# A change to a kernel

A Trainium2 kernel in raw Bass. Each change is traced through the code before it is run; then its result is given, and at the end why.

## The inputs

From the reference program:

~~~python
kernel_name = 'mk_adaln_d2_jaxref_r8_8c1278'
~~~

The reference program's inputs, by name, type and shape:

~~~text
L0_attn_x: float32 [8, 256, 128]
L0_attn_W_dkv: float32 [128, 32]
L0_attn_W_uk: float32 [32, 512]
L0_attn_W_uv: float32 [32, 512]
L0_attn_W_dq: float32 [128, 64]
L0_attn_W_uq: float32 [64, 512]
L0_attn_W_qr: float32 [64, 256]
L0_attn_W_kr: float32 [128, 32]
L0_attn_W_out: float32 [512, 128]
L0_attn_idx_wq: float32 [128, 256]
L0_attn_idx_wk: float32 [128, 64]
L0_attn_idx_w: float32 [4]
L0_attn_raw_delta: float32 [16]
L0_ffn_wqkv: float32 [2, 128, 1536]
L0_ffn_q_scale: float32 [2, 64]
L0_ffn_k_scale: float32 [2, 64]
L0_ffn_wo: float32 [2, 512, 128]
L0_ffn_ln_g: float32 [2, 128]
L0_ffn_ln_b: float32 [2, 128]
L0_ffn_w1: float32 [2, 128, 682]
L0_ffn_b1: float32 [2, 682]
L0_ffn_w2: float32 [2, 341, 128]
L0_ffn_b2: float32 [2, 128]
L0_c: float32 [8, 128]
L0_wmod: float32 [128, 768]
L1_attn_W_qkv: float32 [384, 128]
L1_attn_b_qkv: float32 [384]
L1_attn_W_out: float32 [128, 128]
L1_attn_b_out: float32 [128]
L1_ffn_gate_w: float32 [16, 128]
L1_ffn_expert_bias: float32 [16]
L1_ffn_w_gate: float32 [16, 128, 128]
L1_ffn_w_up: float32 [16, 128, 128]
L1_ffn_w_down: float32 [16, 128, 128]
L1_ffn_shared_gate_w: float32 [128, 128]
L1_ffn_shared_up_w: float32 [128, 128]
L1_ffn_shared_down_w: float32 [128, 128]
L1_c: float32 [8, 128]
L1_wmod: float32 [128, 768]
~~~

## The kernel

This version passes the check below. Parts that the changes do not touch are left out, as marked.

~~~python
import math
from contextlib import ExitStack
import numpy as np
import concourse.bass as bass
from concourse import mybir
F32 = mybir.dt.float32
BF16 = mybir.dt.bfloat16
U32 = mybir.dt.uint32
ALU = mybir.AluOpType
ACT = mybir.ActivationFunctionType
AX = mybir.AxisListType
P = 128
B, L, D = 8, 256, 128
NB = 2
PASSES = B // NB
NT = NB * L // P
W = NB * L
H, DH, DR, DC, DQ = 8, 64, 32, 32, 64
IH = 4
LW, RANKS = 64, 32
GT = L - LW
GP = 4
NG = GT // GP
GF = DC + 2 * DR
WIN = 64
HID = 341
SETUP = ("weights_loaded", "cols_set", "setup_exp", "c_act_ready", "delta_ready", "delta_sin", "mod_mm", "absorb_mm",
         "setup_done", "dve_setup_step", "act_setup_step")
HC = [128, 128, 85]
E1, TOPK = 16, 8
H1, D1 = 16, 8
WMAX = 192
EXCLUDED, FORWARD, TAKEN = -3.0e38, -1.0e30, -3.4e38
MASKED = -1.0e30
SCALE_A = float(DH + DR) ** -0.5
SCALE_1 = 1.0 / math.sqrt(D1)
ROUTE = 2.826
LN_AND_EXP = "natural_log_exp_and_others"
LN_SHIFT = 65536.0
def shape_constants():
# ... lines 41 to 49 left out
    rank = np.arange(LW, LW + RANKS).astype(f)[None, :] * np.tile(theta, 2)[:, None]
# ... lines 51 to 83 left out
    def __init__(self, eng, sem):
        self.eng, self.sem, self.n = eng, sem, 0
    def mark(self, ins):
        ins.then_inc(self.sem, 1)
        self.n += 1
        return self.n
    def wait(self, n=None):
        self.eng.wait_ge(self.sem, self.n if n is None else n)
    def link(self, ins):
        self.mark(ins)
        self.wait()
def program(nc, A, out, idx_scratch, score_scratch):
    ctx = ExitStack()
    with ctx:
        def sb(name, shape, dt=F32):
            return ctx.enter_context(nc.sbuf_tensor(name, shape, dt))
        done = ctx.enter_context(nc.semaphore("pass_done"))
        go = {n: ctx.enter_context(nc.semaphore("go_" + n)) for n in ("sp", "act", "dve", "pe")}
        sems = {}
        def sig(name):
            if name not in sems:
                sems[name] = ctx.enter_context(nc.semaphore(name))
            return sems[name]
        SAf = sb("SAf", [P, 4096])
        loads = []
        def weight(name, shape, src=None):
            t = sb("w_" + name, shape)
            loads.append((t[tuple(slice(None) for _ in shape)], A[name] if src is None else src))
            return t
        ident = weight("ident", [P, P])
# ... lines 114 to 118 left out
        source = weight("source", [P, 2])
# ... lines 120 to 125 left out
        idx_w = sb("idx_w", [P, IH])
# ... lines 127 to 154 left out
        big = sb("big", [P, 2048])
# ... lines 156 to 178 left out
        ropeC = sb("ropeC", [P, 6, DR])
        ropeS = sb("ropeS", [P, 6, DR])
# ... lines 181 to 199 left out
        ka = sb("ka", [P, NT, 2, DC + DR])
        kaT = sb("kaT", [P, W])
        kv_part = [sb(n, [P, NT, GF], BF16) for n in ("kv_hi", "kv_mid", "kv_lo")]
        kv_rem = SAf[:, 0:2 * NT * GF].rearrange("p (s k n) -> p s k n", s=2, k=NT)
        xc, sq, rstd = big[:, 0:W], big[:, W:2 * W], big[:, 2 * W:3 * W]
        irel = big[:, 0:2 * IH * WMAX].rearrange("p (s h n) -> p s h n", s=2, h=IH)
        qa = sb("qa", [P, H, DC + DR])
        qb = sb("qb", [P, H, GF])
        queries = sb("queries", [P, 4 * W + NB * GT * H])
        qaT = queries[:, 0:4 * W].rearrange("p (i n) -> p i n", i=4)
        qbT = queries[0:GF, 4 * W:].rearrange("p (b t h) -> p b t h", b=NB, h=H)
# ... lines 211 to 213 left out
        topi = sb("topi", [P, NT, RANKS], U32)
        topb = sb("topb", [P, NT, RANKS], BF16)
        kto = sb("kto", [P, 4096])
        q_abs, q_mu, q_c, q_s = (kto[:, 256 * i:256 * i + 256] for i in range(4))
        hot0 = kto[:, 0:3072].bitcast(BF16)
        oTa = kto[:, 3072:4096].rearrange("p (i n) -> p i n", i=2)
        kT = kto[:, 0:2048].rearrange("p (i n) -> p i n", i=4)
# ... lines 221 to 223 left out
        hot1 = big[:, 0:LW * RANKS // 2].bitcast(BF16)
        wide = sb("wide", [P, GT * RANKS])
        gath = wide[0:GF, :]
        idxb = wide[:, 3072:6144].bitcast(BF16)
        og = wide[0:DC, 0:GT * H].rearrange("p (t h) -> p t h", h=H)
        qiT = wide[:, 0:1024].rearrange("p (i n) -> p i n", i=2)
        kiT = wide[:, 1024:1536]
# ... lines 231 to 236 left out
        PT = sb("PT", [P, 4, 512])
# ... lines 238 to 247 left out
        ps = ctx.enter_context(nc.psum_tensor("ps", [P, 8, 512], F32))
        def pass_end(eng, name):
            eng.drain().then_inc(done, 1)
            eng.wait_ge(go[name], 1)
            eng.sem_clear(go[name])
        def cols(k):
            return slice(P * k, P * k + P)
        def bcols(b):
            return slice(L * b, L * b + L)
        def keys(T):
            return P if T == 0 else WMAX
        def key_cols(b, T):
            return slice(L * b, L * b + P) if T == 0 else slice(L * b + LW, L * b + L)
        def SA(T, width):
            return SAf[:, 2048 * T:2048 * T + H * width].rearrange("p (h n) -> p h n", h=H)
        def bc(ap, axis, n):
            v = ap.unsqueeze(axis)
            shape = list(v.shape)
            shape[axis] = n
            return v.broadcast_to(shape)
        ls1, rl1 = (t[:, 0:8, :].rearrange("p u h -> p (u h)") for t in (ls, rl))
        def probs1(u):
            return SAf[:, 1024 * (u % 4):1024 * (u % 4) + 1024].rearrange("p (e n) -> p e n", e=4)
        def turned_copy1(eng, u, which, done_):
            z = 2 * u + which
            eng.wait_ge(sig("l1_turned"), z + 1)
            if u >= 2:
                eng.wait_ge(sig("l1_pv"), u - 1)
            if which == 0:
                ins = eng.activation(PT[:, z % 4, :], ps[:, 4 + z % 3, :], ACT.Copy)
            else:
                ins = eng.tensor_copy(PT[:, z % 4, :], ps[:, 4 + z % 3, :])
            ins.then_inc(sig(done_), 1)
        SCORE_BANKS = {0: [(0, (0, 2, 4, 6)), (1, (1, 3, 5, 7))],
# ... lines 282 to 284 left out
        UNITS = {0: [(0, 0), (4, 0)], 1: [(0, 0), (0, 1), (4, 0), (4, 1)]}
        UNITS_BEFORE = [0, 2, 6, 8]
        block = ctx.enter_context(nc.Block())
        @block.sync
        def _(sp):
            for dst, src in loads:
                sp.dma_start(dst, src).then_inc(sig("weights_loaded"), 16)
            for dst, src in rows:
                n = dst.shape[-1] if len(dst.shape) == 2 else dst.shape[1] * dst.shape[2]
                flat = dst[:, :] if len(dst.shape) == 2 else dst[:, :, :].rearrange("p a n -> p (a n)")
                sp.dma_start(flat, src.to_broadcast([P, n])).then_inc(sig("weights_loaded"), 16)
            with sp.Fori(0, PASSES) as it:
                src = A["x"][bass.ds(NB * it, NB), :, :].rearrange("b (t p) d -> p (b t) d", p=P)
                sp.dma_start(x_tok[:, :, :], src).then_inc(sig("x_loaded"), 16)
                for b in range(NB):
                    sp.wait_ge(sig("top_ready"), 2 * b + 2)
                    first = LW * RANKS
                    sp.dma_start(idx_scratch[b, 0:first].rearrange("(p r) -> p r", r=RANKS),
                                 topb[LW:P, 2 * b, :]).then_inc(sig("idx_saved"), 16)
                    sp.dma_start(idx_scratch[b, first:].rearrange("(p r) -> p r", r=RANKS),
                                 topb[:, 2 * b + 1, :]).then_inc(sig("idx_saved"), 16)
                def spread(b):
                    sp.wait_ge(sig("idx_saved"), 32 * NB)
                    if b > 0:
                        sp.wait_ge(sig("gscore_mm"), 3 * b)
                        sp.wait_ge(sig("gathT_mm"), 3 * b)
                    sp.dma_start(idxb, idx_scratch[b:b + 1, :].to_broadcast([P, GT * RANKS]))\
                      .then_inc(sig("idx_spread"), 16)
                spread(0)
                for b in range(NB):
                    for n in range(3):
                        sp.wait_ge(sig("gsc_ready"), 3 * b + n + 1)
                        to = score_scratch[b, n, :].rearrange("(m q c) -> q m c", q=4, c=512)
                        sp.dma_start(to, gsc[:, n, :]).then_inc(sig("gsc_saved"), 16)
                    if b + 1 < NB:
                        spread(b + 1)
                    for n in range(3):
                        sp.wait_ge(sig("gsc_saved"), 48 * (b + 1))
                        T, p0 = (0, LW) if n == 0 else (1, LW * (n - 1))
                        if n == 0 and b > 0:
                            sp.wait_ge(sig("pt_mm"), 6 * b)
                            sp.wait_ge(sig("xg_loaded"), 192 * b)
                        dst = SA(T, keys(T) + RANKS)
                        for t in range(GP):
                            own = score_scratch[b, n, :].rearrange("(t h g u r) -> t u g h r", t=GP, h=H, g=16, u=GP)
                            sp.dma_start(dst[p0 + t:p0 + LW:GP, :, keys(T):], own[t, t])\
                              .then_inc(sig(f"gsc_back{T}"), 16)
                    for T in range(2):
                        sp.wait_ge(sig("att_prob"), 2 * b + T + 1)
                        for n in ([0] if T == 0 else [1, 2]):
                            p0 = LW if n == 0 else LW * (n - 1)
                            for t in range(GP):
                                sp.dma_start(xg[:, n, RANKS * t:RANKS * t + RANKS],
                                             SA(T, keys(T) + RANKS)[p0 + t:p0 + LW:GP, :, keys(T):])\
                                  .then_inc(sig("xg_loaded"), 16)
                sp.wait_ge(sig("a_out"), 2 * NB)
                for i in range(3):
                    sp.dma_start(experts[:, i, :, :], A["experts"][:, i, :, :]).then_inc(sig("experts_loaded"), 16)
                sp.wait_ge(sig("y_ready"), 1)
                dst = out[bass.ds(NB * it, NB), :, :].rearrange("b (t p) d -> p (b t) d", p=P)
                sp.dma_start(dst, y_tok[:, :, :]).then_inc(sig("y_stored"), 16)
                sp.wait_ge(sig("y_stored"), 16)
                pass_end(sp, "sp")
        @block.vector
        def _(dve):
# ... lines 350 to 405 left out
            with dve.Fori(0, PASSES) as it:
                st = Steps(dve, sig("dve_step"))
                st.link(dve.tensor_copy(mod[:, :, :], modT[:, :, bass.ds(NB * it, NB)]))
                def layernorm(n, src, modulate, nout):
                    dve.wait_ge(sig("ln_mean"), n + 1)
                    dve.tensor_tensor(xc, src, ps[:, 0, :], ALU.subtract).then_inc(sig("ln_centered"), 1)
                    dve.wait_ge(sig("ln_centered"), n + 1)
                    dve.wait_ge(sig("ln_rstd"), n + 1)
                    st.link(dve.tensor_tensor(xc, xc, rstd, ALU.mult))
                    modulate()
                def by_batch(c, s, dst):
                    def go_():
                        for b in range(NB):
                            dve.tensor_scalar(dst[:, bcols(b)], xc[:, bcols(b)], mod[:, c, b:b + 1], mod[:, s, b:b + 1],
                                              ALU.mult, ALU.add).then_inc(sig("ln_out"), 1)
                    return go_
                def tile_max(a, T, width, factor):
                    st.link(dve.tensor_reduce(mx[:, a % 4, :], SA(T, width)[:, :, :], AX.X, ALU.max))
                    if factor is None:
                        ins = dve.tensor_scalar(nb[:, a % 4, :], mx[:, a % 4, :], -SCALE_A, None, ALU.mult)
                    else:
                        ins = dve.scalar_tensor_tensor(nb[:, a % 4, :], mx[:, a % 4, :], -1.0, factor, ALU.mult, ALU.mult)
                    ins.then_inc(sig("att_bias"), 1)
# ... lines 429 to 439 left out
                def tile_norm(a, T, width):
                    dve.wait_ge(sig("att_exp"), a + 1)
                    st.link(dve.reciprocal(rl[:, a % 4, :], ls[:, a % 4, :]))
                    v = SA(T, width)[:, :, :]
                    dve.tensor_tensor(v, v, bc(rl[:, a % 4, :], 2, width), ALU.mult).then_inc(sig("att_prob"), 1)
                def tile_pt(a, T):
                    for u in range(len(UNITS[T])):
                        if u % 2:
                            dve.wait_ge(sig("pt_mm"), 12 * (a // 4) + UNITS_BEFORE[a % 4] + u + 1)
                            rows_ = P if UNITS[T][u][1] == 0 else LW
                            dve.tensor_copy(PT[0:rows_, u, :], ps[0:rows_, 4 + u % 3, :]).then_inc(sig("pt_dve"), 1)
# ... lines 451 to 474 left out
                for k in range(NT):
# ... lines 476 to 479 left out
                    iv = iscore[:, b, off:off + width]
                    dve.wait_ge(sig("irel"), 2 * k + 2)
                    for h in range(IH):
                        add = mask_i[:, off:off + n] if h == 0 else iv[:, 0:n]
                        st.link(dve.scalar_tensor_tensor(iv[:, 0:n], irel[:, k % 2, h, 0:n], idx_w[:, h:h + 1], add,
                                                         ALU.mult, ALU.add))
                    if T == 0:
                        st.link(dve.tensor_copy(iv[:, n:width], mask_i[:, n:width]))
                    for r in range(0, RANKS, 8):
                        st.link(dve.max(top8[:, k, r:r + 8], iv))
                        st.link(dve.max_index(topi[:, k, r:r + 8], top8[:, k, r:r + 8], iv))
                        st.link(dve.match_replace(iv, top8[:, k, r:r + 8], iv, TAKEN))
                    dve.tensor_copy(topb[:, k, :], topi[:, k, :]).then_inc(sig("top_ready"), 1)
                v8 = lambda ap: ap.rearrange("p (h n) -> p h n", h=H)
                for k in range(NT):
                    T = k % 2
                    raw = ps[:, 5 + k % 2, 0:H * DR]
                    dve.wait_ge(sig("q2_log"), k + 1)
                    st.link(dve.scalar_tensor_tensor(q_mu, raw, 0.0, q_abs, ALU.max, ALU.add))
                    if k > 0:
                        dve.wait_ge(sig("q_turned"), k)
                    for s, dsts in ((0, (qa[:, :, DC:],)), (1, (qb[:, :, DC:2 * DC], qb[:, :, 2 * DC:]))):
                        C, Sn = ropeC[:, 2 * s + T, :], ropeS[:, 2 * s + T, :]
                        st.mark(dve.tensor_tensor(v8(q_c), v8(q_mu), bc(C, 1, H), ALU.mult))
                        st.mark(dve.tensor_tensor(v8(q_s)[:, :, 0:16], v8(q_mu)[:, :, 16:32], bc(Sn[:, 0:16], 1, H), ALU.mult))
                        st.link(dve.tensor_tensor(v8(q_s)[:, :, 16:32], v8(q_mu)[:, :, 0:16], bc(Sn[:, 16:32], 1, H), ALU.mult))
                        for dst in dsts:
                            dve.tensor_tensor(dst, v8(q_c), v8(q_s), ALU.add).then_inc(sig("q_ready"), 1)
                        dve.wait_ge(sig("q_ready"), 3 * k + (1, 3)[s])
                    dve.wait_ge(sig("q_turned"), k + 1)
                    t0, t1, p0 = (0, LW, LW) if T == 0 else (LW, GT, 0)
                    for i in range(2):
                        src = ps[0:GF, 3 + i, :].rearrange("p (h t) -> p t h", h=4)[:, p0:P, :]
                        dve.tensor_copy(qbT[:, k // 2, t0:t1, 4 * i:4 * i + 4], src).then_inc(sig("qb_copied"), 1)
                for b in range(NB):
                    dve.wait_ge(sig("idx_spread"), 16 * (b + 1))
                    if b > 0:
                        dve.wait_ge(sig("gather_mm"), 12 * b)
                    dve.tensor_scalar(hot0[:, :], idxb, source[:, 0:1], None, ALU.is_equal).then_inc(sig("hot_ready"), 1)
                    dve.tensor_scalar(hot1[:, :], idxb[:, 2 * LW * RANKS:], source[:, 1:2], None, ALU.is_equal)\
                       .then_inc(sig("hot_ready"), 1)
                    dve.wait_ge(sig("hot_ready"), 2 * b + 2)
                    if b > 0:
                        dve.wait_ge(sig("gscore_mm"), 3 * b)
                        dve.wait_ge(sig("gathT_mm"), 3 * b)
                    for g in range(12):
                        dve.wait_ge(sig("gather_mm"), 12 * b + g + 1)
                        dve.tensor_tensor(gath[:, 512 * g:512 * g + 512].rearrange("p (t r) -> p t r", r=RANKS),
                                          ps[0:GF, 2 + g % 2, :].rearrange("p (t r) -> p t r", r=RANKS),
                                          bc(rank_tab[:, :], 1, 16), ALU.mult).then_inc(sig("gath_evac"), 1)
                for b in range(NB):
                    if b > 0:
# ... lines 532 to 554 left out
                def shift(n):
                    v = fT[:, :].rearrange("p (b t) -> p b t", b=NB)
                    dve.tensor_copy(sh[0:64, :, :], v[0:64, :, :]).then_inc(sig("shifted"), 1)
                    dve.tensor_copy(sh[64:P, :, 1:L], v[64:P, :, 0:L - 1]).then_inc(sig("shifted"), 1)
                    dve.wait_ge(sig("shifted"), 2 * n + 2)
                for l in range(2):
                    shift(2 * l)
                    for k in range(NT):
                        T = k % 2
# ... lines 564 to 605 left out
                    def affine():
                        dve.tensor_scalar(hT[:, :], xc, ln_gb[:, l, 0:1], ln_gb[:, l, 1:2], ALU.mult, ALU.add)\
                           .then_inc(sig("ln_out"), 1)
# ... lines 609 to 683 left out
        def _(act):
# ... lines 685 to 695 left out
            with act.Fori(0, PASSES) as it:
# ... lines 697 to 700 left out
                def layernorm(n):
                    act.wait_ge(sig("ln_centered"), n + 1)
                    act.activation(sq, xc, ACT.Square).then_inc(sig("ln_squared"), 1)
                    act.wait_ge(sig("ln_var"), n + 1)
                    st.link(act.activation(rstd, ps[:, 1, :], ACT.Ln, bias=eps_col[:, :]))
                    act.activation(rstd, rstd, ACT.Exp, scale=-0.5).then_inc(sig("ln_rstd"), 1)
                def tile_exp(a, T, width, scale):
                    act.wait_ge(sig("att_bias"), a + 1)
                    for h in range(H):
                        v = SA(T, width)[:, h, :]
                        ins = act.activation(v, v, ACT.Exp, bias=nb[:, a % 4, h:h + 1],
                                             scale=SCALE_A if scale is None else scale[:, h:h + 1],
                                             accum_out=ls[:, a % 4, h:h + 1])
                    ins.then_inc(sig("att_exp"), 1)
                def tile_pt(a, T):
                    for u in range(0, len(UNITS[T]), 2):
                        act.wait_ge(sig("pt_mm"), 12 * (a // 4) + UNITS_BEFORE[a % 4] + u + 1)
                        act.activation(PT[:, u, :], ps[:, 4 + u % 3, :], ACT.Copy).then_inc(sig("pt_act"), 1)
                def tile_out(a, dst):
                    act.wait_ge(sig("att_pv"), a + 1)
                    n = dst.shape[1]
                    act.activation(dst[:, :, cols(a % 4)], ps[:, 7, 0:n * P].rearrange("p (i n) -> p i n", i=n), ACT.Copy)\
                       .then_inc(sig("o_copied"), 1)
# ... lines 724 to 727 left out
                act.wait_ge(sig("a_proj"), 4)
                act.activation(cqT[:, :], ps[0:DQ, 2, :], ACT.Copy).then_inc(sig("a_copied"), 1)
                act.wait_ge(sig("kv_proj"), 1)
                kvp = ps[:, 6, 0:NT * (DC + DR)].rearrange("p (k n) -> p k n", k=NT)
                act.activation(kr_abs[:, :, :], kvp[:, :, DC:], ACT.Abs).then_inc(sig("kr_abs"), 1)
                act.wait_ge(sig("kr_abs"), 1)
                st.link(act.activation(kr_abs[:, :, :], kr_abs[:, :, :], ACT.Exp, scale=-1.0))
                act.activation(kr_abs[:, :, :], kr_abs[:, :, :], ACT.Ln, bias=one_col[:, :]).then_inc(sig("kr_log"), 1)
                for k in range(NT):
                    n = LW if k % 2 == 0 else WMAX
                    act.wait_ge(sig("iscore_mm"), k + 1)
                    if k >= 2:
                        act.wait_ge(sig("top_ready"), k - 1)
                    for j in range(2):
                        act.activation(irel[:, k % 2, j:j + 3:2, 0:n],
                                       ps[:, 2 + 2 * (k % 2) + j, 0:2 * n].rearrange("p (h n) -> p h n", h=2),
                                       ACT.Relu).then_inc(sig("irel"), 1)
                act.wait_ge(sig("kaT_turned"), 1)
                act.activation(kaT[:, :], ps[:, 7, :], ACT.Copy).then_inc(sig("ka_copied"), 1)
                for k in range(NT):
                    act.wait_ge(sig("q2_mm"), k + 1)
                    if k > 0:
                        act.wait_ge(sig("q_ready"), 3 * k)
                    st.link(act.activation(q_abs, ps[:, 5 + k % 2, 0:H * DR], ACT.Abs))
                    st.link(act.activation(q_abs, q_abs, ACT.Exp, scale=-1.0))
                    act.activation(q_abs, q_abs, ACT.Ln, bias=one_col[:, :]).then_inc(sig("q2_log"), 1)
                    if k > 0:
                        act.wait_ge(sig("q_turned"), k)
                    lat = ps[:, k % 2, 0:256].rearrange("p (h n) -> p h n", h=H)
                    act.activation(qa[:, :, 0:DC], lat, ACT.Copy).then_inc(sig("q_latent"), 1)
                    act.activation(qb[:, :, 0:DC], lat, ACT.Copy).then_inc(sig("q_latent"), 1)
                    act.wait_ge(sig("q_turned"), k + 1)
                    act.activation(qaT[:, :, cols(k)], ps[:, 2, :].rearrange("p (i n) -> p i n", i=4), ACT.Copy)\
                       .then_inc(sig("qa_copied"), 1)
                for b in range(NB):
                    if b > 0:
                        act.wait_ge(sig("gsc_saved"), 48 * b)
                    for n in range(3):
                        act.wait_ge(sig("gathT_mm"), 3 * b + n + 1)
                        act.activation(gathT[:, b, 16 * n:16 * n + 16, :],
                                       ps[:, n % 2, :].rearrange("p (j c) -> p j c", c=DC), ACT.Copy)\
                           .then_inc(sig("gathT_ready"), 1)
                        act.wait_ge(sig("gscore_mm"), 3 * b + n + 1)
                        act.activation(gsc[:, n, :], ps[:, 5 + n, :], ACT.Copy).then_inc(sig("gsc_ready"), 1)
                for b in range(NB):
                    for T in range(2):
# ... lines 774 to 790 left out
                    def values(b, c):
                        act.wait_ge(sig("v_mm"), 6 * l + 3 * b + c + 1)
                        r = LW if c == 2 else P
                        act.activation(vt[0:r, b, c, :], ps[0:r, 4 + c % 2, :], ACT.Copy).then_inc(sig("v_copied"), 1)
                    def squares(k):
                        m = NT * l + k
                        act.wait_ge(sig("qk_mm"), m + 1)
                        if k >= 2:
                            act.wait_ge(sig("ssq_ready"), m - 1)
                        act.activation(SAf[:, 1024 * (k % 2):1024 * (k % 2) + 1024]
                                       .rearrange("p (s n) -> p s n", s=2),
                                       ps[:, 2 * (k % 2):2 * (k % 2) + 2, :], ACT.Square).then_inc(sig("qk_squared"), 1)
# ... lines 803 to 879 left out
        def _(pe):
# ... lines 881 to 901 left out
            with pe.Fori(0, PASSES) as it:
# ... lines 903 to 906 left out
                def layernorm(n, src):
                    mm(ps[:, 0, :], mean_mat[:, :], src, start=True, stop=True).then_inc(sig("ln_mean"), 1)
                    pe.wait_ge(sig("ln_squared"), n + 1)
                    mm(ps[:, 1, :], mean_mat[:, :], sq, start=True, stop=True).then_inc(sig("ln_var"), 1)
                def tile_scores(a, T, kk):
                    b, k = (a % 4) // 2, a % 4
                    n = keys(T)
                    for bank, heads in SCORE_BANKS[T]:
                        for j, h in enumerate(heads):
                            r = slice(DH * (h % 2), DH * (h % 2) + DH)
                            last = mm(ps[:, bank, n * j:n * j + n], qaT[r, h // 2, cols(k)], kk(r, h, key_cols(b, T)),
                                      start=True, stop=True)
                    last.then_inc(sig("att_mm"), 1)
                def tile_pt(a, T, width):
                    for u, (h0, c) in enumerate(UNITS[T]):
                        first, n = (0, P) if c == 0 else (P, LW)
                        if u == 3:
                            pe.wait_ge(sig("pt_act"), pt_act(a) + 1)
                        for i in range(4):
                            last = pe.transpose(ps[0:n, 4 + u % 3, P * i:P * i + P],
                                                SA(T, width)[:, h0 + i, first:first + n], ident[:, :])
                        last.then_inc(sig("pt_mm"), 1)
                def pt_act(a):
                    return 6 * (a // 4) + UNITS_BEFORE[a % 4] // 2
# ... lines 931 to 962 left out
                for k in range(NT):
                    b, T = k // 2, k % 2
                    n = LW if T == 0 else WMAX
                    if k >= 2:
                        pe.wait_ge(sig("irel"), 2 * k - 2)
                    for h in (0, 2, 1, 3):
                        r = slice(DH * (h % 2), DH * (h % 2) + DH)
# ... lines 970 to 974 left out
                    last = pe.transpose(ps[:, 7, cols(k)], ka[:, k, :, :].rearrange("p s n -> p (s n)"), ident[:, :])
                last.then_inc(sig("kaT_turned"), 1)
                pe.wait_ge(sig("irel"), 2 * NT)
                for k in range(NT):
                    if k >= 2:
                        pe.wait_ge(sig("q_ready"), 3 * k - 3)
                        pe.wait_ge(sig("q_latent"), 2 * k - 2)
                    mm(ps[:, k % 2, 0:H * DC], cqT[:, cols(k)], w_q2[:, 0:H * DC], start=True, stop=True)
                    mm(ps[:, 5 + k % 2, 0:H * DR], cqT[:, cols(k)], w_q2[:, H * DC:], start=True, stop=True)\
                      .then_inc(sig("q2_mm"), 1)
                    pe.wait_ge(sig("q_ready"), 3 * k + 3)
                    pe.wait_ge(sig("q_latent"), 2 * k + 2)
                    if k > 0:
                        pe.wait_ge(sig("qa_copied"), k)
                        pe.wait_ge(sig("qb_copied"), 2 * k)
                    for i in range(4):
                        pe.transpose(ps[:, 2, P * i:P * i + P], qa[:, 2 * i:2 * i + 2, :].rearrange("p h n -> p (h n)"),
                                     ident[:, :])
                    for h in range(H):
                        last = pe.transpose(ps[0:GF, 3 + h // 4, P * (h % 4):P * (h % 4) + P], qb[:, h, :], ident[:, :])
                    last.then_inc(sig("q_turned"), 1)
                pe.wait_ge(sig("kv_split"), 5)
                pe.wait_ge(sig("qa_copied"), NT)
                pe.wait_ge(sig("qb_copied"), 2 * NT)
                for b in range(NB):
                    pe.wait_ge(sig("hot_ready"), 2 * b + 2)
                    for g in range(12):
                        if 12 * b + g >= 2:
# ... lines 1003 to 1010 left out
                    for n in range(3):
                        pe.wait_ge(sig("gath_evac"), 12 * b + 4 * n + 4)
                        if b > 0:
                            pe.wait_ge(sig("gsc_ready"), 3 * (b - 1) + n + 1)
                        for q in range(4):
                            for blk in range(4):
                                t = 64 * n + 16 * q + 4 * blk
                                last = mm(ps[32 * q:32 * q + 32, 5 + n, P * blk:P * blk + P],
                                          qbT[:, b, t:t + GP, :].rearrange("p t h -> p (t h)"),
                                          gath[:, RANKS * t:RANKS * t + P], start=True, stop=True)
                        last.then_inc(sig("gscore_mm"), 1)
                        if 3 * b + n >= 2:
                            pe.wait_ge(sig("gathT_ready"), 3 * b + n - 1)
                        for j in range(16):
                            c0 = P * (16 * n + j)
                            last = pe.transpose(ps[:, n % 2, DC * j:DC * j + DC], gath[0:DC, c0:c0 + P], ident[0:DC, 0:DC])
                        last.then_inc(sig("gathT_mm"), 1)
                pe.wait_ge(sig("gathT_ready"), 6)
                pe.wait_ge(sig("ka_copied"), 1)
# ... lines 1030 to 1071 left out
                    def values(b, c):
                        n = 6 * l + 3 * b + c
                        if n > 0:
                            pe.wait_ge(sig("v_copied"), n)
                        first, m = ((0, P), (LW, P), (L - LW, LW))[c]
                        mm(ps[0:m, 4 + c % 2, :], sh[:, b, first:first + m], wqkv[:, l, 1024:], start=True, stop=True)\
                          .then_inc(sig("v_mm"), 1)
                    def queries_keys(k):
                        m = NT * l + k
                        if k >= 2:
                            pe.wait_ge(sig("qk_ready"), m - 1)
                            pe.wait_ge(sig("qk_squared"), m - 1)
                        x = sh[:, k // 2, P * (k % 2):P * (k % 2) + P]
                        bank = 2 * (k % 2)
                        mm(ps[:, bank, :], x, wqkv[:, l, 0:512], start=True, stop=True)
                        mm(ps[:, bank + 1, :], x, wqkv[:, l, 512:1024], start=True, stop=True).then_inc(sig("qk_mm"), 1)
# ... lines 1088 to 1108 left out
                    def scores0(a, T):
                        k, n = a % 4, keys(T)
                        for h in range(H):
                            bank, j = (h // 4, h % 4) if T == 0 else (h // 2, h % 2)
                            last = mm(ps[:, bank, n * j:n * j + n], q_half[:, h // 2, h % 2, cols(k)],
                                      kT[:, h // 2, key_cols(k // 2, T)], start=True, stop=True)
                        last.then_inc(sig("att_mm"), 1)
                    def values0(a, T):
                        b = (a % 4) // 2
                        tile_pv(a, T, DH, lambda h, c: vt[0:(P if c == 0 else LW), b, T + c, DH * h:DH * h + DH])
# ... lines 1119 to 1157 left out
                def scores1(u):
                    k = u // 4
                    pe.wait_ge(sig("q_own"), u + 1)
                    if u >= 2:
                        pe.wait_ge(sig("l1_exp"), u - 1)
                    for e in range(4):
                        last = mm(ps[:, 2 * (u % 2) + e // 2, L * (e % 2):L * (e % 2) + L], q_own[:, u % 4, e, :],
                                  k1T[:, bcols(k // 2)], start=True, stop=True)
                    last.then_inc(sig("l1_mm"), 1)
                def turn1(u):
                    pe.wait_ge(sig("l1_exp"), u + 1)
                    for z in (2 * u, 2 * u + 1):
                        if z >= 3:
                            pe.wait_ge(sig("l1_pt_act" if (z - 3) % 2 == 0 else "l1_pt_dve"), (z - 3) // 2 + 1)
                        for i in range(4):
                            e, c = 2 * (z % 2) + i // 2, i % 2
                            last = pe.transpose(ps[:, 4 + z % 3, P * i:P * i + P], probs1(u)[:, e, P * c:P * c + P], ident[:, :])
                        last.then_inc(sig("l1_turned"), 1)
                def values1(u):
                    k, g = u // 4, u % 4
                    pe.wait_ge(sig("l1_pt_act"), u + 1)
                    pe.wait_ge(sig("l1_pt_dve"), u + 1)
                    for e in range(4):
                        for c in range(2):
                            z, i = 2 * u + e // 2, 2 * (e % 2) + c
                            last = mm(ps[32 * g:32 * g + 32, 7, cols(k)], v_own[:, 2 * (k // 2) + c, g, e, :],
                                      PT[:, z % 4, P * i:P * i + P], start=(e == 0 and c == 0), stop=(e == 3 and c == 1))
                    last.then_inc(sig("l1_pv"), 1)
# ... lines 1186 to 1208 left out
                def expert_in(e):
                    s = e % 2
                    if e >= 2:
                        pe.wait_ge(sig("e_silu"), e - 1)
                    mm(ps[:, s, :], experts[:, 0, e, :], hT[:, :], start=True, stop=True).then_inc(sig("e_gate"), 1)
                    if e >= 2:
                        pe.wait_ge(sig("e_hidden"), e - 1)
                    mm(ps[:, 2 + s, :], experts[:, 1, e, :], hT[:, :], start=True, stop=True).then_inc(sig("e_up"), 1)
                def expert_weight(e):
                    if e < E1:
                        mm(ps[:, 4 + e % 2, :], bc(ident[0:E1, e], 1, P), combT[:, :], start=True, stop=True)\
                          .then_inc(sig("e_comb"), 1)
# ... lines 1221 to 1243 left out
        def _(pool):
            pool.wait_ge(sig("setup_done"), 1)
            with pool.Fori(0, PASSES) as it:
                pool.memset(pdiag[:, :, :, :], 0.0).then_inc(sig("pdiag_zero"), 1)
                pool.wait_ge(sig("kvsrc_ready"), 1)
                hi, mid, lo = kv_part
                pool.tensor_copy(hi[:, :, :], kvsrc[:, :, :]).then_inc(sig("kv_split"), 1)
                pool.wait_ge(sig("kv_split"), 1)
                pool.tensor_tensor(kv_rem[:, 0, :, :], kvsrc[:, :, :], hi[:, :, :], ALU.subtract).then_inc(sig("kv_split"), 1)
                pool.wait_ge(sig("kv_split"), 2)
                pool.tensor_copy(mid[:, :, :], kv_rem[:, 0, :, :]).then_inc(sig("kv_split"), 1)
                pool.wait_ge(sig("kv_split"), 3)
                pool.tensor_tensor(kv_rem[:, 1, :, :], kv_rem[:, 0, :, :], mid[:, :, :], ALU.subtract)\
                    .then_inc(sig("kv_split"), 1)
                pool.wait_ge(sig("kv_split"), 4)
                pool.tensor_copy(lo[:, :, :], kv_rem[:, 1, :, :]).then_inc(sig("kv_split"), 1)
                pool.wait_ge(sig("a_out"), 2 * NB)
                pool.memset(q_half[DH:P, :, 0, :], 0.0).then_inc(sig("q_zero"), 1)
                pool.memset(q_half[0:DH, :, 1, :], 0.0).then_inc(sig("q_zero"), 1)
                pool.wait_ge(sig("f_done"), 2)
                pool.memset(v_own[:, :, :, :, :], 0.0).then_inc(sig("v_zero"), 1)
                pool.wait_ge(sig("q1_copied"), 1)
                for u in range(4 * NT):
                    k, g = u // 4, u % 4
                    if u >= 4:
                        pool.wait_ge(sig("l1_mm"), u - 3)
                    pool.tensor_tensor(q_own[:, u % 4, :, :], bc(q1T[:, cols(k)], 1, 4),
                                       bc(own_head[:, 4 * g:4 * g + 4], 2, P), ALU.mult).then_inc(sig("q_own"), 1)
                pool.drain().then_inc(done, 1)
                pool.wait_ge(done, 5)
                pool.sem_clear(done)
                for name in sorted(sems):
                    if name not in SETUP:
                        pool.sem_clear(sems[name])
                for name in sorted(go):
                    pool.sem_inc(go[name], 1)
def lay_out(a):
# ... lines 1281 to 1297 left out
    o["delta_col"] = np.tile(n["L0_attn_raw_delta"], GF // (DR // 2)).reshape(GF, 1)
# ... lines 1299 to 1327 left out
def kernel(**inputs):
# ... lines 1329 to 1332 left out
    A = {k: nc.dram_tensor("in_" + k, v.shape, mybir.dt.from_np(v.dtype), kind="ExternalInput").ap()
         for k, v in arrays.items()}
    out = nc.dram_tensor("out_x", (B, L, D), F32, kind="ExternalOutput").ap()
    idx = nc.dram_tensor("idx_scratch", (NB, GT * RANKS), BF16, kind="Internal").ap()
    scores = nc.dram_tensor("score_scratch", (NB, 3, P * 512), F32, kind="Internal").ap()
# ... lines 1338 to 1341 left out
~~~

## The check

Each version is built for the chip and then run in the instruction-level simulator with its race detector on. The run must end, and the outputs must be finite and agree with the reference within bounds. A version can fail by a data race, a semaphore race, a deadlock, NaN or inf, wrong values, a read of memory that it has not written, or a refusal by the build. The simulator fills memory that was never written with NaN and refuses most reads of bytes that still belong to an earlier tile.

## Change 1, to the kernel above

~~~diff
--- before.py
+++ after.py
@@ -200,11 +200,11 @@
         ka = sb("ka", [P, NT, 2, DC + DR])
         kaT = sb("kaT", [P, W])
         kv_part = [sb(n, [P, NT, GF], BF16) for n in ("kv_hi", "kv_mid", "kv_lo")]
-        kv_rem = SAf[:, 0:2 * NT * GF].rearrange("p (s k n) -> p s k n", s=2, k=NT)
         xc, sq, rstd = big[:, 0:W], big[:, W:2 * W], big[:, 2 * W:3 * W]
-        irel = big[:, 0:2 * IH * WMAX].rearrange("p (s h n) -> p s h n", s=2, h=IH)
-        qa = sb("qa", [P, H, DC + DR])
-        qb = sb("qb", [P, H, GF])
+        kv_rem = big[:, 0:2 * NT * GF].rearrange("p (s k n) -> p s k n", s=2, k=NT)
+        qa = [sb("qa", [P, H * (DC + DR)]), big[:, 1024:1024 + H * (DC + DR)]]
+        qa = [t[:, 0:H * (DC + DR)].rearrange("p (h n) -> p h n", h=H) for t in qa]
+        qb = [t[:, 0:H * GF].rearrange("p (h n) -> p h n", h=H) for t in (sb("qb", [P, H * GF]), SAf)]
         queries = sb("queries", [P, 4 * W + NB * GT * H])
         qaT = queries[:, 0:4 * W].rearrange("p (i n) -> p i n", i=4)
         qbT = queries[0:GF, 4 * W:].rearrange("p (b t h) -> p b t h", b=NB, h=H)
@@ -214,7 +214,7 @@
         topi = sb("topi", [P, NT, RANKS], U32)
         topb = sb("topb", [P, NT, RANKS], BF16)
         kto = sb("kto", [P, 4096])
-        q_abs, q_mu, q_c, q_s = (kto[:, 256 * i:256 * i + 256] for i in range(4))
+        irel = kto[:, 1024:4096].rearrange("p (k h n) -> p k h n", k=NT, h=IH)
         hot0 = kto[:, 0:3072].bitcast(BF16)
         oTa = kto[:, 3072:4096].rearrange("p (i n) -> p i n", i=2)
         kT = kto[:, 0:2048].rearrange("p (i n) -> p i n", i=4)
@@ -224,7 +224,7 @@
         hot1 = big[:, 0:LW * RANKS // 2].bitcast(BF16)
         wide = sb("wide", [P, GT * RANKS])
         gath = wide[0:GF, :]
-        idxb = wide[:, 3072:6144].bitcast(BF16)
+        idxb = [wide[:, 3072:6144].bitcast(BF16), SAf[:, 1024:4096].bitcast(BF16)]
         og = wide[0:DC, 0:GT * H].rearrange("p (t h) -> p t h", h=H)
         qiT = wide[:, 0:1024].rearrange("p (i n) -> p i n", i=2)
         kiT = wide[:, 1024:1536]
@@ -265,6 +265,7 @@
             shape = list(v.shape)
             shape[axis] = n
             return v.broadcast_to(shape)
+        q_tmp = [[PT[:, 2 * s + i // 2, 256 * (i % 2):256 * (i % 2) + 256] for i in range(4)] for s in range(2)]
         ls1, rl1 = (t[:, 0:8, :].rearrange("p u h -> p (u h)") for t in (ls, rl))
         def probs1(u):
             return SAf[:, 1024 * (u % 4):1024 * (u % 4) + 1024].rearrange("p (e n) -> p e n", e=4)
@@ -300,27 +301,22 @@
                     sp.wait_ge(sig("top_ready"), 2 * b + 2)
                     first = LW * RANKS
                     sp.dma_start(idx_scratch[b, 0:first].rearrange("(p r) -> p r", r=RANKS),
-                                 topb[LW:P, 2 * b, :]).then_inc(sig("idx_saved"), 16)
+                                 topb[LW:P, 2 * b, :]).then_inc(sig(f"idx_saved{b}"), 16)
                     sp.dma_start(idx_scratch[b, first:].rearrange("(p r) -> p r", r=RANKS),
-                                 topb[:, 2 * b + 1, :]).then_inc(sig("idx_saved"), 16)
-                def spread(b):
-                    sp.wait_ge(sig("idx_saved"), 32 * NB)
-                    if b > 0:
-                        sp.wait_ge(sig("gscore_mm"), 3 * b)
-                        sp.wait_ge(sig("gathT_mm"), 3 * b)
-                    sp.dma_start(idxb, idx_scratch[b:b + 1, :].to_broadcast([P, GT * RANKS]))\
-                      .then_inc(sig("idx_spread"), 16)
-                spread(0)
+                                 topb[:, 2 * b + 1, :]).then_inc(sig(f"idx_saved{b}"), 16)
+                    sp.wait_ge(sig(f"idx_saved{b}"), 32)
+                    sp.dma_start(idxb[b], idx_scratch[b:b + 1, :].to_broadcast([P, GT * RANKS]))\
+                      .then_inc(sig(f"idx_spread{b}"), 16)
                 for b in range(NB):
                     for n in range(3):
                         sp.wait_ge(sig("gsc_ready"), 3 * b + n + 1)
                         to = score_scratch[b, n, :].rearrange("(m q c) -> q m c", q=4, c=512)
                         sp.dma_start(to, gsc[:, n, :]).then_inc(sig("gsc_saved"), 16)
-                    if b + 1 < NB:
-                        spread(b + 1)
                     for n in range(3):
                         sp.wait_ge(sig("gsc_saved"), 48 * (b + 1))
                         T, p0 = (0, LW) if n == 0 else (1, LW * (n - 1))
+                        if n == 0 and b == 0:
+                            sp.wait_ge(sig("hot_ready"), 2 * NB)
                         if n == 0 and b > 0:
                             sp.wait_ge(sig("pt_mm"), 6 * b)
                             sp.wait_ge(sig("xg_loaded"), 192 * b)
@@ -481,7 +477,7 @@
                     dve.wait_ge(sig("irel"), 2 * k + 2)
                     for h in range(IH):
                         add = mask_i[:, off:off + n] if h == 0 else iv[:, 0:n]
-                        st.link(dve.scalar_tensor_tensor(iv[:, 0:n], irel[:, k % 2, h, 0:n], idx_w[:, h:h + 1], add,
+                        st.link(dve.scalar_tensor_tensor(iv[:, 0:n], irel[:, k, h, 0:n], idx_w[:, h:h + 1], add,
                                                          ALU.mult, ALU.add))
                     if T == 0:
                         st.link(dve.tensor_copy(iv[:, n:width], mask_i[:, n:width]))
@@ -490,33 +486,14 @@
                         st.link(dve.max_index(topi[:, k, r:r + 8], top8[:, k, r:r + 8], iv))
                         st.link(dve.match_replace(iv, top8[:, k, r:r + 8], iv, TAKEN))
                     dve.tensor_copy(topb[:, k, :], topi[:, k, :]).then_inc(sig("top_ready"), 1)
-                v8 = lambda ap: ap.rearrange("p (h n) -> p h n", h=H)
-                for k in range(NT):
-                    T = k % 2
-                    raw = ps[:, 5 + k % 2, 0:H * DR]
-                    dve.wait_ge(sig("q2_log"), k + 1)
-                    st.link(dve.scalar_tensor_tensor(q_mu, raw, 0.0, q_abs, ALU.max, ALU.add))
-                    if k > 0:
-                        dve.wait_ge(sig("q_turned"), k)
-                    for s, dsts in ((0, (qa[:, :, DC:],)), (1, (qb[:, :, DC:2 * DC], qb[:, :, 2 * DC:]))):
-                        C, Sn = ropeC[:, 2 * s + T, :], ropeS[:, 2 * s + T, :]
-                        st.mark(dve.tensor_tensor(v8(q_c), v8(q_mu), bc(C, 1, H), ALU.mult))
-                        st.mark(dve.tensor_tensor(v8(q_s)[:, :, 0:16], v8(q_mu)[:, :, 16:32], bc(Sn[:, 0:16], 1, H), ALU.mult))
-                        st.link(dve.tensor_tensor(v8(q_s)[:, :, 16:32], v8(q_mu)[:, :, 0:16], bc(Sn[:, 16:32], 1, H), ALU.mult))
-                        for dst in dsts:
-                            dve.tensor_tensor(dst, v8(q_c), v8(q_s), ALU.add).then_inc(sig("q_ready"), 1)
-                        dve.wait_ge(sig("q_ready"), 3 * k + (1, 3)[s])
-                    dve.wait_ge(sig("q_turned"), k + 1)
-                    t0, t1, p0 = (0, LW, LW) if T == 0 else (LW, GT, 0)
-                    for i in range(2):
-                        src = ps[0:GF, 3 + i, :].rearrange("p (h t) -> p t h", h=4)[:, p0:P, :]
-                        dve.tensor_copy(qbT[:, k // 2, t0:t1, 4 * i:4 * i + 4], src).then_inc(sig("qb_copied"), 1)
                 for b in range(NB):
-                    dve.wait_ge(sig("idx_spread"), 16 * (b + 1))
+                    dve.wait_ge(sig(f"idx_spread{b}"), 16)
                     if b > 0:
                         dve.wait_ge(sig("gather_mm"), 12 * b)
-                    dve.tensor_scalar(hot0[:, :], idxb, source[:, 0:1], None, ALU.is_equal).then_inc(sig("hot_ready"), 1)
-                    dve.tensor_scalar(hot1[:, :], idxb[:, 2 * LW * RANKS:], source[:, 1:2], None, ALU.is_equal)\
+                    else:
+                        dve.wait_ge(sig("kv_split"), 5)
+                    dve.tensor_scalar(hot0[:, :], idxb[b], source[:, 0:1], None, ALU.is_equal).then_inc(sig("hot_ready"), 1)
+                    dve.tensor_scalar(hot1[:, :], idxb[b][:, 2 * LW * RANKS:], source[:, 1:2], None, ALU.is_equal)\
                        .then_inc(sig("hot_ready"), 1)
                     dve.wait_ge(sig("hot_ready"), 2 * b + 2)
                     if b > 0:
@@ -736,36 +713,44 @@
                 for k in range(NT):
                     n = LW if k % 2 == 0 else WMAX
                     act.wait_ge(sig("iscore_mm"), k + 1)
-                    if k >= 2:
-                        act.wait_ge(sig("top_ready"), k - 1)
                     for j in range(2):
-                        act.activation(irel[:, k % 2, j:j + 3:2, 0:n],
+                        act.activation(irel[:, k, j:j + 3:2, 0:n],
                                        ps[:, 2 + 2 * (k % 2) + j, 0:2 * n].rearrange("p (h n) -> p h n", h=2),
                                        ACT.Relu).then_inc(sig("irel"), 1)
                 act.wait_ge(sig("kaT_turned"), 1)
                 act.activation(kaT[:, :], ps[:, 7, :], ACT.Copy).then_inc(sig("ka_copied"), 1)
-                for k in range(NT):
+                def query_parts(k):
+                    q_abs, q_mu = q_tmp[k % 2][0:2]
+                    raw = ps[:, 5 + k % 2, 0:H * DR]
                     act.wait_ge(sig("q2_mm"), k + 1)
-                    if k > 0:
-                        act.wait_ge(sig("q_ready"), 3 * k)
-                    st.link(act.activation(q_abs, ps[:, 5 + k % 2, 0:H * DR], ACT.Abs))
+                    if k >= 2:
+                        act.wait_ge(sig("q_ready"), 3 * (k - 1))
+                        act.wait_ge(sig("q_turned"), k - 1)
+                    st.link(act.activation(q_abs, raw, ACT.Abs))
                     st.link(act.activation(q_abs, q_abs, ACT.Exp, scale=-1.0))
+                    act.activation(q_mu, raw, ACT.Relu).then_inc(sig("q2_log"), 1)
                     act.activation(q_abs, q_abs, ACT.Ln, bias=one_col[:, :]).then_inc(sig("q2_log"), 1)
-                    if k > 0:
-                        act.wait_ge(sig("q_turned"), k)
                     lat = ps[:, k % 2, 0:256].rearrange("p (h n) -> p h n", h=H)
-                    act.activation(qa[:, :, 0:DC], lat, ACT.Copy).then_inc(sig("q_latent"), 1)
-                    act.activation(qb[:, :, 0:DC], lat, ACT.Copy).then_inc(sig("q_latent"), 1)
+                    act.activation(qa[k % 2][:, :, 0:DC], lat, ACT.Copy).then_inc(sig("q_latent"), 1)
+                    act.activation(qb[k % 2][:, :, 0:DC], lat, ACT.Copy).then_inc(sig("q_latent"), 1)
+                query_parts(0)
+                for k in range(NT):
+                    if k + 1 < NT:
+                        query_parts(k + 1)
                     act.wait_ge(sig("q_turned"), k + 1)
                     act.activation(qaT[:, :, cols(k)], ps[:, 2, :].rearrange("p (i n) -> p i n", i=4), ACT.Copy)\
                        .then_inc(sig("qa_copied"), 1)
+                    t0, t1, p0 = (0, LW, LW) if k % 2 == 0 else (LW, GT, 0)
+                    for i in range(2):
+                        src = ps[0:GF, 3 + i, :].rearrange("p (h t) -> p t h", h=4)[:, p0:P, :]
+                        act.activation(qbT[:, k // 2, t0:t1, 4 * i:4 * i + 4], src, ACT.Copy).then_inc(sig("qb_copied"), 1)
                 for b in range(NB):
                     if b > 0:
                         act.wait_ge(sig("gsc_saved"), 48 * b)
                     for n in range(3):
                         act.wait_ge(sig("gathT_mm"), 3 * b + n + 1)
                         act.activation(gathT[:, b, 16 * n:16 * n + 16, :],
-                                       ps[:, n % 2, :].rearrange("p (j c) -> p j c", c=DC), ACT.Copy)\
+                                       ps[:, (3 * b + n) % 2, :].rearrange("p (j c) -> p j c", c=DC), ACT.Copy)\
                            .then_inc(sig("gathT_ready"), 1)
                         act.wait_ge(sig("gscore_mm"), 3 * b + n + 1)
                         act.activation(gsc[:, n, :], ps[:, 5 + n, :], ACT.Copy).then_inc(sig("gsc_ready"), 1)
@@ -975,23 +960,27 @@
                     last = pe.transpose(ps[:, 7, cols(k)], ka[:, k, :, :].rearrange("p s n -> p (s n)"), ident[:, :])
                 last.then_inc(sig("kaT_turned"), 1)
                 pe.wait_ge(sig("irel"), 2 * NT)
-                for k in range(NT):
+                def queries_raw(k):
                     if k >= 2:
-                        pe.wait_ge(sig("q_ready"), 3 * k - 3)
+                        pe.wait_ge(sig("q2_log"), 2 * k - 2)
                         pe.wait_ge(sig("q_latent"), 2 * k - 2)
                     mm(ps[:, k % 2, 0:H * DC], cqT[:, cols(k)], w_q2[:, 0:H * DC], start=True, stop=True)
                     mm(ps[:, 5 + k % 2, 0:H * DR], cqT[:, cols(k)], w_q2[:, H * DC:], start=True, stop=True)\
                       .then_inc(sig("q2_mm"), 1)
+                queries_raw(0)
+                for k in range(NT):
+                    if k + 1 < NT:
+                        queries_raw(k + 1)
                     pe.wait_ge(sig("q_ready"), 3 * k + 3)
                     pe.wait_ge(sig("q_latent"), 2 * k + 2)
                     if k > 0:
                         pe.wait_ge(sig("qa_copied"), k)
                         pe.wait_ge(sig("qb_copied"), 2 * k)
                     for i in range(4):
-                        pe.transpose(ps[:, 2, P * i:P * i + P], qa[:, 2 * i:2 * i + 2, :].rearrange("p h n -> p (h n)"),
-                                     ident[:, :])
+                        pe.transpose(ps[:, 2, P * i:P * i + P],
+                                     qa[k % 2][:, 2 * i:2 * i + 2, :].rearrange("p h n -> p (h n)"), ident[:, :])
                     for h in range(H):
-                        last = pe.transpose(ps[0:GF, 3 + h // 4, P * (h % 4):P * (h % 4) + P], qb[:, h, :], ident[:, :])
+                        last = pe.transpose(ps[0:GF, 3 + h // 4, P * (h % 4):P * (h % 4) + P], qb[k % 2][:, h, :], ident[:, :])
                     last.then_inc(sig("q_turned"), 1)
                 pe.wait_ge(sig("kv_split"), 5)
                 pe.wait_ge(sig("qa_copied"), NT)
@@ -1012,8 +1001,8 @@
                         pe.wait_ge(sig("gath_evac"), 12 * b + 4 * n + 4)
                         if b > 0:
                             pe.wait_ge(sig("gsc_ready"), 3 * (b - 1) + n + 1)
-                        for q in range(4):
-                            for blk in range(4):
+                        for blk in range(4):
+                            for q in range(4):
                                 t = 64 * n + 16 * q + 4 * blk
                                 last = mm(ps[32 * q:32 * q + 32, 5 + n, P * blk:P * blk + P],
                                           qbT[:, b, t:t + GP, :].rearrange("p t h -> p (t h)"),
@@ -1023,7 +1012,7 @@
                             pe.wait_ge(sig("gathT_ready"), 3 * b + n - 1)
                         for j in range(16):
                             c0 = P * (16 * n + j)
-                            last = pe.transpose(ps[:, n % 2, DC * j:DC * j + DC], gath[0:DC, c0:c0 + P], ident[0:DC, 0:DC])
+                            last = pe.transpose(ps[:, (3 * b + n) % 2, DC * j:DC * j + DC], gath[0:DC, c0:c0 + P], ident[0:DC, 0:DC])
                         last.then_inc(sig("gathT_mm"), 1)
                 pe.wait_ge(sig("gathT_ready"), 6)
                 pe.wait_ge(sig("ka_copied"), 1)
@@ -1244,6 +1233,7 @@
         def _(pool):
             pool.wait_ge(sig("setup_done"), 1)
             with pool.Fori(0, PASSES) as it:
+                st = Steps(pool, sig("pool_step"))
                 pool.memset(pdiag[:, :, :, :], 0.0).then_inc(sig("pdiag_zero"), 1)
                 pool.wait_ge(sig("kvsrc_ready"), 1)
                 hi, mid, lo = kv_part
@@ -1257,6 +1247,23 @@
                     .then_inc(sig("kv_split"), 1)
                 pool.wait_ge(sig("kv_split"), 4)
                 pool.tensor_copy(lo[:, :, :], kv_rem[:, 1, :, :]).then_inc(sig("kv_split"), 1)
+                v8 = lambda ap: ap.rearrange("p (h n) -> p h n", h=H)
+                for k in range(NT):
+                    T = k % 2
+                    q_abs, q_mu, q_c, q_s = q_tmp[k % 2]
+                    pool.wait_ge(sig("q2_log"), 2 * k + 2)
+                    st.link(pool.tensor_tensor(q_mu, q_mu, q_abs, ALU.add))
+                    if k >= 2:
+                        pool.wait_ge(sig("q_turned"), k - 1)
+                    qa_, qb_ = qa[k % 2], qb[k % 2]
+                    for s, dsts in ((0, (qa_[:, :, DC:],)), (1, (qb_[:, :, DC:2 * DC], qb_[:, :, 2 * DC:]))):
+                        C, Sn = ropeC[:, 2 * s + T, :], ropeS[:, 2 * s + T, :]
+                        st.mark(pool.tensor_tensor(v8(q_c), v8(q_mu), bc(C, 1, H), ALU.mult))
+                        st.mark(pool.tensor_tensor(v8(q_s)[:, :, 0:16], v8(q_mu)[:, :, 16:32], bc(Sn[:, 0:16], 1, H), ALU.mult))
+                        st.link(pool.tensor_tensor(v8(q_s)[:, :, 16:32], v8(q_mu)[:, :, 0:16], bc(Sn[:, 16:32], 1, H), ALU.mult))
+                        for dst in dsts:
+                            pool.tensor_tensor(dst, v8(q_c), v8(q_s), ALU.add).then_inc(sig("q_ready"), 1)
+                        pool.wait_ge(sig("q_ready"), 3 * k + (1, 3)[s])
                 pool.wait_ge(sig("a_out"), 2 * NB)
                 pool.memset(q_half[DH:P, :, 0, :], 0.0).then_inc(sig("q_zero"), 1)
                 pool.memset(q_half[0:DH, :, 1, :], 0.0).then_inc(sig("q_zero"), 1)
~~~

### Trace

1. Hunks in order.
 - `kv_rem` moves from SAf to big[0:768]. `irel` leaves big. `qa` and `qb` become pairs, with qa[1]=big[1024:1536] and qb[1]=SAf[0:768].
 - `irel` becomes kto[1024:4096] with NT slots. The kto names q_abs..q_s disappear.
 - `idxb` becomes [wide 3072:6144, SAf 1024:4096]. `q_tmp` lies over PT.
 - SP: `idx_saved{b}`, `idx_spread{b}`, the early spread, and a new wait `hot_ready` 4.
 - DVE: the irel index is k, the query block is removed, and `kv_split` 5 is added.
 - ACT: the `top_ready` wait is removed, `query_parts` is added, `q2_log` counts twice per k, the qbT copies arrive, and the gathT bank is (3b+n)%2.
 - PE: `queries_raw` runs one ahead, qa/qb are indexed k%2, the gscore loops are swapped, and the gathT bank changes.
 - Pool: `pool_step` and the query rotary block.

2. Sizes: NT=4 and GF=96. `kv_rem` is 2*4*96=768 columns, qa is 8*64=512, qb is 8*96=768, and irel is 4*4*192=3072, which fills kto[1024:4096]. Each idxb is 6144 bf16, or 3072 words. All views fit. Storage does not grow: qa and qb keep one own allocation each, and the rest are views.

3. big. Does `kv_rem` over xc/sq meet the layernorm? Pool writes it only after `kvsrc_ready`. That data comes through the projections, which need `ln_out`, the last read of xc. sq was read by the `ln_var` matmul before that. The producer lines of kvsrc are left out, so this rests on data flow. hot1 = big[0:1024] covers `kv_rem`, and the new `dve.wait_ge(sig("kv_split"), 5)` orders it at b=0. qa[1] starts at 1024, clear of both `kv_rem` and hot1. Its old owner rstd was read before `ln_out`, upstream of `q2_mm`.

4. kto. ACT writes four separate irel slots, so the removed `top_ready` wait protected only slot reuse. DVE reads slot k after `irel` 2k+2. hot0 = kto[0:3072] is written by DVE after its linked reads of slot 3, and `irel` 8 means ACT has finished writing. Reuse of the score banks 2..5 stays guarded by PE's wait `irel` 2k-2.

5. SAf and the early spread. At b=0 SP waits `top_ready` 2, saves, waits `idx_saved0` 32 (both DMAs in full), then fills wide[3072:6144]. PE may still read qiT and kiT for k=2,3; these are wide[0:1536], disjoint. b=1 fills SAf[1024:4096] while qb[1] uses SAf[0:768], also disjoint. Separate semaphores per b leave no mixed counts.

6. Can `gsc_back` overwrite idxb[1] or qb[1]? SA(0,160) covers 0:1280 and SA(1,224) covers 2048:3840, so both could. `sp.wait_ge(sig("hot_ready"), 2 * NB)` needs both compares of b=1, the last reads of idxb[1]. The last read of qb[1] is `q_turned` 4. PE passes it before any gather, hence before `gscore_mm`, `gsc_ready` and `gsc_saved`. The attention scores follow PE's wait `gathT_ready` 6, and the b=1 gather behind it needs `hot_ready` 4.

7. Does that wait close a cycle? `hot_ready` 4 needs `idx_spread1` (issued already) and `gather_mm` 12. PE reaches 12 with the b=0 hot tiles and evacuations. ACT at b=1 needs `gsc_saved` 48, issued before SP blocks. No edge returns to `gsc_back`, so there is no cycle.

8. gath writes at g>=6 cover idxb[0]. DVE waits `hot_ready` 2 first. At b=1 the old waits `gscore_mm` 3 and `gathT_mm` 3 protect gath itself.

9. Query pipeline. PE: raw(0), raw(1), wait `q_ready` 3 and `q_latent` 2, transposes, `q_turned` 1. Then raw(2) waits `q2_log` 2 and `q_latent` 2, and overwrites banks 0 and 5. `q2_log` 2 covers Relu and the later Ln; Abs was linked. Middle, k=1: wait `q_ready` 6, `q_latent` 4, `qa_copied` 1, `qb_copied` 2. Last, raw(3) waits `q2_log` 4 and `q_latent` 4, then `q_ready` 12. ACT: parts(0), parts(1), wait `q_turned` 1, the copies, then parts(2) waiting `q_ready` 3 and `q_turned` 1. All of these are reachable: Pool k=0 needs only `q2_log` 2 and k=1 needs 4, both issued before ACT's first `q_turned` wait.

10. Temporaries. For k=2 ACT rewrites q_tmp[0] after `q_ready` 3, which is all of k=0. Pool adds in place under `link`. q_c and q_s are marked or linked before the sum, and `q_ready` 3k+1 protects the rewrite at s=1. PT's attention copies come after all query work. Pool touches only SBUF. The Trainium skill's GPSIMD page warns that consecutive Pool instructions do not synchronise the Q7 cores; every dependence here has a wait and also stays on the same partitions.

11. Values: relu(x)+ln(1+exp(-|x|)) equals the old max(raw,0)+q_abs. The latent writes 0:DC and Pool writes DC:, so bytes are disjoint, and PE waits for both counts.

12. PSUM. Did another reader still use bank 6 when raw(1) moved ahead of `q_ready` 3? `kvp` is bank 6. ACT's read precedes its irel work. A DVE reader for ka or kvsrc would lie in lines left out, as does PE's wait before transposing ka. ka depends on `kr_log` and kvp, so PE's transposes follow at least ka's production. Whether every kvp read comes before that signal is not printed; this stays a residual risk. Transposes use 2,3,4 after `irel` 8, and the gather uses 2,3 after `qa_copied` 4 and `qb_copied` 8.

13. gathT banks: m=3b+n runs 0..5 over banks 0,1,0,1,0,1. For m>=2 the wait is `gathT_ready` m-1, exactly the copy of m-2. ACT reads the same index.

14. gscore swap: every matmul is a complete start/stop group, so the zero-region clearing that the Trainium skill's PSUM page describes loses no partial sum. `last` is still q=3, blk=3. The skill allows different column tiles in one bank, and matmuls complete in program order.

15. qbT on ACT: source ps[0:96], a strided SBUF destination, the same ranges as before. PE waits `qb_copied` 8 before reading it. ACT waits `q_turned` k+1 before copying.

16. Reset: `pool_step` and the per-b semaphores enter `sems` before Pool's clearing loop and are not in SETUP, so they are cleared after `done` 5. Pool's own steps are waited by link.

17. Weighing: no printed line yields a failure. The riskiest new access is the `gsc_back` DMA over idxb[1] in SAf, closed by `hot_ready` 4. What remains is the earlier write of bank 6 against unprinted DVE reads, and unprinted aliases. The forecast is a pass.

Verdict before the run: it passes the check (chance of passing: 77 in 100).

### Result

The version passed the check.

## Why change 1 passed

A near version failed with a data race:

~~~text
RaceCondition: Single-core race (core 0)
WRITE(SAf) without proper synchronization with prior op READ(SAf) which is DVE instruction #179, but this WRITE is only synchronized with DVE instructions through #178. The current op is SDMA packets on HWDGE queue of SP (qSPDynamicHW) engines 0,1,2,3,4,5,6,7,8,9,10,11,12,13,14,15 (#54 on engine 0).
[cut]
~~~

From that version to this one:

~~~diff
--- before.py
+++ after.py
@@ -316,4 +316,6 @@
                         sp.wait_ge(sig("gsc_saved"), 48 * (b + 1))
                         T, p0 = (0, LW) if n == 0 else (1, LW * (n - 1))
+                        if n == 0 and b == 0:
+                            sp.wait_ge(sig("hot_ready"), 2 * NB)
                         if n == 0 and b > 0:
                             sp.wait_ge(sig("pt_mm"), 6 * b)
@@ -749,5 +751,5 @@
                         act.wait_ge(sig("gathT_mm"), 3 * b + n + 1)
                         act.activation(gathT[:, b, 16 * n:16 * n + 16, :],
-                                       ps[:, n % 2, :].rearrange("p (j c) -> p j c", c=DC), ACT.Copy)\
+                                       ps[:, (3 * b + n) % 2, :].rearrange("p (j c) -> p j c", c=DC), ACT.Copy)\
                            .then_inc(sig("gathT_ready"), 1)
                         act.wait_ge(sig("gscore_mm"), 3 * b + n + 1)
@@ -1011,5 +1013,5 @@
                         for j in range(16):
                             c0 = P * (16 * n + j)
-                            last = pe.transpose(ps[:, n % 2, DC * j:DC * j + DC], gath[0:DC, c0:c0 + P], ident[0:DC, 0:DC])
+                            last = pe.transpose(ps[:, (3 * b + n) % 2, DC * j:DC * j + DC], gath[0:DC, c0:c0 + P], ident[0:DC, 0:DC])
                         last.then_inc(sig("gathT_mm"), 1)
                 pe.wait_ge(sig("gathT_ready"), 6)
~~~

The place where this change could most easily break is `SAf[:, 1024:4096]`. It now holds `idxb[1]` from the early index spread until DVE has made both `ALU.is_equal` compares of b=1.

At b=0 SP writes the same tensor with the `gsc_back` DMAs. `SA(0,160)` covers columns 0:1280 and `SA(1,224)` covers 2048:3840, so both reach into `idxb[1]`. The older wait, `gsc_saved` 48, leads back through `gsc_ready` 3 and `gscore_mm` 3 to `gath_evac` 12. That is the last DVE work of b=0 in the gather loop and says nothing about b=1.

`sp.wait_ge(sig("hot_ready"), 2 * NB)` asks for 4, which only the second compare of b=1 completes. The near version lacked that line. Its message names an SP DMA as the WRITE(SAf), ordered with DVE only through #178, against a READ(SAf) by #179. That read is likely the first b=1 compare, right after the last b=0 evacuation.

The deciding rule comes from the code and the message: the writer needs a wait that covers the last reader. The kernel before the change kept `idxb` in `wide` only, so SAf had no such reader. The wait closes no cycle: both spreads and the score saves of b=0 are issued before it. A chip run is not run.

The trace in hindsight. Steps 6 and 7 decided it. Step 6 named the overlap of the `gsc_back` writes with `idxb[1]` and closed it with `hot_ready` 4; step 7 showed that the wait can be met. The near version's message confirms the danger in step 6. The bank 6 doubt in step 12 rested on left-out lines; the passing run shows no such conflict under the simulator. Step 3 rested on data flow for `kvsrc_ready`, whose producer is not printed. Step 13, on the gathT banks, holds on recount: for m=3 the wait is `gathT_ready` 2 and bank 1 was last copied by m=1.

To carry over. When a prefetched buffer is moved onto memory that a later DMA fills, check that the DMA's issuer waits for the last read of the last prefetched batch, not only for the batch whose results it carries.
